# A change to a kernel

A Trainium2 kernel in raw Bass. Each change is traced through the code before it is run; then its result is given, and at the end why.

## The inputs

From the reference program:

~~~python
kernel_name = 'mk_xattn_ffn_d1_seqx_r2_e02f20'
~~~

The reference program's inputs, by name, type and shape:

~~~text
x: float32 [4, 1024, 1024]
ctx_512: float32 [4, 1024, 256]
L0_xattn_W0: float32 [8, 256, 128]
L0_xattn_a_self0: float32 [8, 128]
L0_xattn_a_neigh0: float32 [8, 128]
L0_xattn_b0: float32 [8, 128]
L0_xattn_W1: float32 [8, 1024, 128]
L0_xattn_a_self1: float32 [8, 128]
L0_xattn_a_neigh1: float32 [8, 128]
L0_xattn_b1: float32 [8, 128]
L0_ffn_Wr: float32 [1024, 1]
L0_ffn_br: float32 [1]
L0_ffn_W1: float32 [1024, 4096]
L0_ffn_b1: float32 [4096]
L0_ffn_W2: float32 [4096, 1024]
L0_ffn_b2: float32 [1024]
~~~

## The kernel

This version passes the check below. Parts that the changes do not touch are left out, as marked.

~~~python
from contextlib import ExitStack
import concourse.bass as bass
from concourse import mybir
F32 = mybir.dt.float32
F32R = mybir.dt.float32r
I32 = mybir.dt.int32
U32 = mybir.dt.uint32
ALU = mybir.AluOpType
ACT = mybir.ActivationFunctionType
AX = mybir.AxisListType
P = 128
B, N, D = 4, 1024, 1024
FI = 256
H, FO = 8, 128
FF = 4096
TOP = N // 8
NT = N // P
KI = FI // P
KD = D // P
HALF = 512
NV = 5
GROUP = 256
GT = GROUP // P
CAP = N // 2
CT = CAP // P
NQ = CAP // GROUP
SLOTS = 2 * CT
GS = 2 * GT
NF = FF // P
FG = 4
MASK = -1.0e10
LRELU = 0.2
EPS = 1e-5
RSQRT_MAGIC = float(0x5F3759DF)
# ... lines 35 to 43 stand in the diff
class Count:
    def __init__(self, sem):
        self.sem, self.base, self.n, self.loops = sem, 0, 0, []
    def inc(self, instruction):
        self.n += 1
        return instruction.then_inc(self.sem, 1)
    def value(self):
        return self.base + self.n
    def enter(self, i, first, each):
        self.loops.append((self.base, self.n, each))
        self.base, self.n = (i - first) * each + (self.base + self.n), 0
    def leave(self, turns):
        self.base, n, each = self.loops.pop()
        assert self.n == each, (self.n, each)
        self.n = n + turns * each
def rsqrt(dve, step, v, y, t):
    step(dve.tensor_scalar(y.bitcast(I32), v.bitcast(I32), -0.5, RSQRT_MAGIC, ALU.mult, ALU.add))
    for _ in range(4):
        step(dve.tensor_tensor(t, y, v, ALU.mult))
        step(dve.tensor_tensor(t, t, y, ALU.mult))
        step(dve.tensor_scalar(t, t, -0.5, 1.5, ALU.mult, ALU.add))
        step(dve.tensor_tensor(y, y, t, ALU.mult))
def make_constants(sb, sem):
    k = Names()
    k.ident = sb("ident", [P, P])
    k.ones = sb("ones", [P, P])
    k.below = sb("below", [P, P])
    k.slot_i = sb("slot_i", [P, P], I32)
    k.slot = sb("slot", [P, P])
    k.row_i = sb("row_i", [P, NT], I32)
    k.row = sb("row", [P, NT])
    pool_made, dve_made = sem("pool_made"), sem("dve_made")
    def pool(e):
        e.memset(k.ident[:], 1.0).then_inc(pool_made, 1)
        e.memset(k.ones[:], 1.0).then_inc(pool_made, 1)
        e.memset(k.below[:], 1.0).then_inc(pool_made, 1)
        e.wait_ge(pool_made, 3)
        e.affine_select(out=k.ident[:], in_=k.ident[:], compare_op=ALU.is_equal, fill=0.0, base=0,
                        pattern=[[1, P]], channel_multiplier=-1).then_inc(pool_made, 1)
        e.affine_select(out=k.below[:], in_=k.below[:], compare_op=ALU.is_gt, fill=0.0, base=0,
                        pattern=[[-1, P]], channel_multiplier=1).then_inc(pool_made, 1)
        e.iota(k.slot_i[:], [[1, P]], base=0, channel_multiplier=0).then_inc(pool_made, 1)
        e.iota(k.row_i[:], [[P, NT]], base=0, channel_multiplier=1).then_inc(pool_made, 1)
    k.pool = pool
    def dve(e):
        e.wait_ge(pool_made, 7)
        e.tensor_copy(k.slot[:], k.slot_i[:]).then_inc(dve_made, 1)
        e.tensor_copy(k.row[:], k.row_i[:]).then_inc(dve_made, 1)
        e.wait_ge(dve_made, 2)
    k.dve = dve
    def pe(e):
        e.wait_ge(dve_made, 2)
    k.pe = pe
    return k
def make_ending(nc, sb, big, late, sem, k, a, out, feat_dram, ps):
    s = Names()
    s.index = sb("index", [P, NT], U32)
    s.row = sb("row_now", [P, NT])
    s.wr_sum = sb("wr_sum", [P, 1])
    s.br = sb("br", [P, 1])
    s.bn = sb("bn", [P, 2, 2, 6])
    s.stats = sb("stats", [P, NT, 2])
    s.dot = sb("dot", [P, NT])
    s.var = sb("var", [P, NT])
    s.rstd = sb("rstd", [P, NT])
    s.tmp = sb("tmp", [P, NT])
# ... lines 110 to 116 stand in the diff
    s.token = sb("token", [P, B, 2], U32)
    s.weight = sb("weight", [P, B])
    with ExitStack() as place:
        s.w2s = [late(place, "fw2_hi", [P, FG, D], F32R), late(place, "fw2_lo", [P, FG, D], F32R)]
    s.x1 = big("x1", [P, NT, D])
    s.xin = big("xin", [P, 2, D])
    s.wr = big("wr", [P, D])
    s.diag = big("diag", [P, NT, P])
    spread_ps = ps[:, 5:7].rearrange("p a b -> p (a b)")
    s.products = spread_ps
    counted = s.diag[:].rearrange("p t c -> p (t c)")
    pick_ps = ps[:, 7, 0:NV]
    s.x_in = [sem("x_in0"), sem("x_in1")]
    s.feat_in = sem("feat_in")
    s.x1_made = sem("x1_made")
    s.base_made = sem("base_made")
    s.base_out = sem("base_out")
    s.consts_in = sem("consts_in")
    s.diag_made = sem("diag_made")
    s.spread = sem("spread")
    s.onehot_made = sem("onehot_made")
    s.picked = sem("picked")
    s.v = Count(sem("dve_step"))
    def done(ins):
        s.v.inc(ins)
        nc.vector.wait_ge(s.v.sem, s.v.value())
    s.done = done
    def sp_consts(e):
        e.dma_start(s.wr[:], a.wr.to_broadcast([P, D])).then_inc(s.consts_in, 16)
        e.dma_start(s.br[:], a.br.rearrange("(a o) -> a o", a=1).to_broadcast([P, 1])).then_inc(s.consts_in, 16)
    s.sp_consts = sp_consts
    def dve_consts(e):
        e.wait_ge(s.consts_in, 32)
        done(e.reduce_sum(s.wr_sum[:], s.wr[:], axis=AX.X))
        done(e.memset(s.ranks[:], 0.0))
        done(e.tensor_copy(s.row[:], k.row[:]))
    s.dve_consts = dve_consts
    def sp_tile(e, b, t, first=False):
        if not first:
            e.wait_ge(s.x1_made, b * NT + t - 1)
        e.dma_start(s.xin[:, t % 2], a.x[bass.ds((b * NT + t) * P, P), :]).then_inc(s.x_in[t % 2], 16)
    s.sp_tile = sp_tile
# ... lines 159 to 168 left out
    def dve_tile(e, b, t):
        e.wait_ge(s.x1_made, b * NT + t + 1)
        for h in range(2):
            s.v.inc(e.bn_stats(s.bn[:, t % 2, h], s.x1[:, t, h * HALF:(h + 1) * HALF]))
        e.wait_ge(s.v.sem, s.v.value())
        s.v.inc(e.tensor_tensor_reduce(out=s.products, in0=s.x1[:, t], in1=s.wr[:], scale=1.0, scalar=0.0,
                                       op0=ALU.mult, op1=ALU.add, accum_out=s.dot[:, t:t + 1]))
        done(e.bn_aggr(s.stats[:, t], s.bn[:, t % 2].rearrange("p h s -> p (h s)")))
    s.dve_tile = dve_tile
    def dve_norm(e, b):
# ... lines 179 to 183 left out
        done(e.tensor_scalar(s.shift[:], s.tmp[:], -1.0, -1.0, ALU.mult, ALU.add))
        done(e.tensor_scalar(s.tmp[:], mean, s.wr_sum[:, 0:1], -1.0, ALU.mult, ALU.mult))
        done(e.tensor_tensor(s.tmp[:], s.tmp[:], s.dot[:], ALU.add))
        done(e.tensor_tensor(s.tmp[:], s.tmp[:], s.rstd[:], ALU.mult))
        done(e.tensor_scalar(s.values[:, :, 1], s.tmp[:], s.br[:, 0:1], None, ALU.add))
        s.v.inc(e.tensor_copy(s.values[:, :, 0], s.row[:]))
        s.v.inc(e.tensor_copy(s.values[:, :, 2], s.index[:]))
        s.v.inc(e.tensor_copy(s.values[:, :, 3], mean))
        s.v.inc(e.tensor_copy(s.values[:, :, 4], s.rstd[:]))
        e.wait_ge(s.v.sem, s.v.value())
        done(e.tensor_scalar(s.row[:], s.row[:], float(N), None, ALU.add))
        for t in range(NT):
            e.tensor_scalar(s.diag[:, t], k.ident[:], s.values[:, t, 1:2], None, ALU.mult).then_inc(s.diag_made, 1)
    s.dve_norm = dve_norm
    def act_base(e, b, t):
        e.wait_ge(s.diag_made, b * NT + NT)
        e.activation(s.x1[:, t], s.x1[:, t], ACT.Identity, scale=s.scale[:, t:t + 1],
                     bias=s.shift[:, t:t + 1]).then_inc(s.base_made, 1)
    s.act_base = act_base
    def sp_base(e, b, t):
        e.wait_ge(s.base_made, b * NT + t + 1)
        e.dma_start(out[bass.ds((b * NT + t) * P, P), :], s.x1[:, t]).then_inc(s.base_out, 16)
    s.sp_base = sp_base
    def pe_spread(e, b):
        e.wait_ge(s.diag_made, b * NT + NT)
        for t in range(NT):
            ins = e.matmul(spread_ps[:, t * P:(t + 1) * P], k.ones[:], s.diag[:, t], start=True, stop=True)
        ins.then_inc(s.spread, 1)
    s.pe_spread = pe_spread
    def dve_rank(e, b, t):
        if t == 0:
            e.wait_ge(s.spread, b + 1)
        own, at = s.values[:, t, 1:2], t * P
# ... lines 217 to 229 stand in the diff
        for t in range(NT):
            e.tensor_scalar(s.diag[:, t], k.slot[:], s.rank[:, t:t + 1], None,
                            ALU.is_equal).then_inc(s.onehot_made, 1)
    s.dve_onehot = dve_onehot
    def pe_pick(e, b):
        e.wait_ge(s.onehot_made, b * NT + NT)
        for t in range(NT):
            ins = e.matmul(pick_ps, s.diag[:, t], s.values[:, t], start=(t == 0), stop=(t == NT - 1))
        ins.then_inc(s.picked, 1)
    s.pe_pick = pe_pick
    def dve_chosen(e, b):
        e.wait_ge(s.picked, b + 1)
        done(e.tensor_copy(s.chosen[:, bass.ds(b * NV, NV)], pick_ps))
    s.dve_chosen = dve_chosen
    return s
def make_ffn(nc, big, sem, k, s, a, out, feat_dram, ps):
    f = Names()
    NTOK = B * TOP
    NO = 2 * B
    NGRP = NF // FG
    fx = big("fx", [P, B, D])
    acc = fx
    rows = big("rows", [P, B, D])
    fxT = [big("fxT_hi", [P, KD, NTOK], F32R), big("fxT_lo", [P, KD, NTOK], F32R)]
    w1 = big("fw1", [P, FG, KD, P])
    w1s = [big("fw1_hi", [P, 2, KD, P], F32R), big("fw1_lo", [P, 2, KD, P], F32R)]
    w2 = big("fw2", [P, FG, D])
    hid = big("hid", [P, 2, NTOK])
    hids = [big("hid_hi", [P, FG, NTOK], F32R), big("hid_lo", [P, FG, NTOK], F32R)]
    b2 = big("fb2", [P, D])
    w2s = s.w2s
    b1 = big("fb1", [P, NF])
    wl = big("wl", [P, P])
# ... lines 263 to 315 left out
    def dve_tokens(e):
        done(e.memset(wl[:], 0.0))
        for b in range(B):
            v.inc(e.tensor_copy(s.token[:, b, 0:1], s.chosen[:, b * NV:b * NV + 1]))
            v.inc(e.tensor_copy(s.token[:, b, 1:2], s.chosen[:, b * NV + 2:b * NV + 3]))
            e.wait_ge(v.sem, v.value())
            e.tensor_copy(wl[:, b:b + 1], s.chosen[:, b * NV + 1:b * NV + 2]).then_inc(tok_made, 1)
    def dve_rows(e, b):
        e.wait_ge(tok_in, 32 * B)
        at = b * NV
        done(e.tensor_tensor(rows[:, b], rows[:, b], fx[:, b], ALU.add))
        done(e.tensor_scalar(fx[:, b], rows[:, b], s.chosen[:, at + 3:at + 4], s.chosen[:, at + 4:at + 5],
# ... lines 328 to 335 left out
    def dve(e):
# ... lines 337 to 356 left out
        for b in range(B):
            v.inc(e.tensor_copy(acc[:, b], b2[:]))
# ... lines 359 to 364 left out
        def turn(i, first=False, last=False):
# ... lines 366 to 375 left out
            if not last:
# ... lines 377 to 385 left out
        turn(0, first=True)
        with e.Fori(1, NGRP - 1) as i:
            turn(i)
        turn(NGRP - 1, last=True)
# ... lines 390 to 394 left out
    def act(e):
        def w1_high(i, j, first=False):
# ... lines 397 to 400 left out
        w1_high(0, 0, first=True)
        w1_high(0, 1, first=True)
# ... lines 403 to 408 left out
        e.activation(wl[:], ps[:, 4, 0:P], ACT.Exp, bias=soft[:, 1:2], accum_out=soft[:, 2:3]).then_inc(wl_exp, 1)
        e.wait_ge(bias_in, 32)
        e.wait_ge(s.base_out, B * NT * 16)
        def turn(i, first=False, last=False):
# ... lines 413 to 426 left out
            if not last:
                for j in range(2):
                    w1_high(i + 1, j)
        def b1c(i, j):
            return b1[:, i * FG + j:i * FG + j + 1] if isinstance(i, int) else b1[:, bass.ds(i * FG + j, 1)]
        turn(0, first=True)
        with e.Fori(1, NGRP - 1) as i:
            turn(i)
        turn(NGRP - 1, last=True)
    f.act = act
    def pe(e):
# ... lines 438 to 443 left out
                e.wait_ge(fx_lo, q - 3)
            for c in range(4):
                ins = e.transpose(ps[:, q % 4, c * P:(c + 1) * P], fx[:, b, (c0 + c) * P:(c0 + c + 1) * P], k.ident[:])
            ins.then_inc(fx_turned, 1)
        e.wait_ge(wl_soft, 2)
        e.matmul(ps[:, 4, 0:B], wl[:], k.ident[:, 0:B], start=True, stop=True).then_inc(wl_back, 1)
        e.wait_ge(fx_lo, NO)
        def turn(i, first):
            for j in range(FG):
                c = i * FG + j
                e.wait_ge(w1_lo, c + 1)
                if not (first and j < 2):
                    e.wait_ge(gelu, c - 1)
                for kk in range(KD):
                    for n, (w, x) in enumerate(PARTS):
                        ins = e.matmul(ps[:, j % 2], w1s[w][:, j % 2, kk], fxT[x][:, kk],
                                       start=(kk == 0 and n == 0), stop=(kk == KD - 1 and n == 2))
                ins.then_inc(up_made, 1)
            for o in range(NO):
                b, h = o // 2, o % 2
                if not (first and o < 2):
                    e.wait_ge(added, i * NO + o - 1)
                for j in range(FG):
                    if o == 0:
                        e.wait_ge(w2_lo, i * FG + j + 1)
                        e.wait_ge(hid_lo, i * FG + j + 1)
                    for n, (w, x) in enumerate(PARTS):
                        ins = e.matmul(ps[:, 2 + o % 2], hids[w][:, j, b * P:(b + 1) * P],
                                       w2s[x][:, j, h * HALF:(h + 1) * HALF],
                                       start=(j == 0 and n == 0), stop=(j == FG - 1 and n == 2))
                ins.then_inc(down_made, 1)
        groups(e, turn)
    f.pe = pe
    return f
# ... lines 478 to 486 stand in the diff
    with ExitStack() as ctx:
        def sem(name):
            return ctx.enter_context(nc.semaphore(name))
        def maker(stack):
            return lambda name, shape, dt=F32: stack.enter_context(nc.sbuf_tensor(name, shape, dt))
        def late(stack, name, shape, dt):
            return stack.enter_context(nc.sbuf_tensor(name, shape, dt))
        ps = ctx.enter_context(nc.psum_tensor("ps", [P, 8, HALF], F32))
        small = maker(ctx)
        k = make_constants(small, sem)
        b0 = small("b0", [P, H])
        att_sq = small("att_sq", [P, FO])
        bounds = small("bounds", [P, P])
        total = small("total", [P, 2])
        q = small("q", [P, 16])
        lead_sq = small("lead_sq", [P, NT])
        top = small("top", [P, NT, 8])
        top_at = small("top_at", [P, NT, 8], U32)
        lead_row = small("lead_row", [P, 1])
        argmax_f = small("argmax_f", [P, NT])
        argmax = small("argmax", [P, NT], U32)
        argmax_own = small("argmax_own", [P, NT], U32)
        twice = small("twice", [P, NT], U32)
        twice_f = small("twice_f", [P, NT])
        twice_row = small("twice_row", [P, NT], U32)
        bits = small("bits", [P, 2, NT], U32)
        parts = small("parts", [P, 2, NT])
        first_row = small("first_row", [P, 1])
        first_slot = small("first_slot", [P, 1])
        upper = small("upper", [P, NT, NT])
        present = small("present", [P, NT + 1])
        place = small("place", [P, NT + 1])
        place_i = small("place_i", [P, NT], U32)
# ... lines 520 to 534 left out
        with ExitStack() as layers:
            big = maker(layers)
            w0s = [big("w0_hi", [P, KI, D], F32R), big("w0_lo", [P, KI, D], F32R)]
            w1s = [big("w1_hi", [P, KD, D], F32R), big("w1_lo", [P, KD, D], F32R)]
# ... lines 539 to 541 left out
            cs = big("cs", [P, 2 * FI])
            cxT = [big("cxT_hi", [P, KI, GROUP], F32R), big("cxT_lo", [P, KI, GROUP], F32R)]
            hT = [big("hT_hi", [P, 2, KD, GROUP], F32R), big("hT_lo", [P, 2, KD, GROUP], F32R)]
# ... lines 545 to 547 left out
            xa = big("xa", [P, 2, D])
# ... lines 549 to 551 left out
        att = cs[0:2 * H, 0:2 * FO].rearrange("p (l o) -> p l o", l=2)
# ... lines 553 to 565 left out
        l1_made, l1_acts, y_made = sem("l1_made"), sem("l1_acts"), sem("y_made")
        y_out = [sem("y_out0"), sem("y_out1")]
        xa_in = [sem("xa_in0"), sem("xa_in1")]
        xa_read, xa_squared, argmax_made, argmax_out = sem("xa_read"), sem("xa_squared"), sem("argmax_made"), sem("argmax_out")
        index_in, bound_made, bound_spread = sem("index_in"), sem("bound_made"), sem("bound_spread_made")
        def over_graphs(e, body):
# ... lines 572 to 574 left out
            body(B - 1, last=True)
        def pe_turn(e, b, gq, first=False):
# ... lines 577 to 585 left out
        def act_turned(e, g, first=False):
            e.wait_ge(cx_turned, g + 1)
            if not first:
                e.wait_ge(l0_made, g * KD)
# ... lines 590 to 594 left out
        def sp_square(e, n, first=False):
            if not first:
                e.wait_ge(cs_squared, n)
            e.dma_start(cs[:].rearrange("p (r f) -> p r f", r=2),
                        a.ctx[bass.ds(n * (2 * P), 2 * P), :].rearrange("(r p) f -> p r f", p=P)).then_inc(cs_in, 16)
        def act_square(e, n):
            e.wait_ge(cs_in, (n + 1) * 16)
            column = ctx_sq[:, n:n + 1] if isinstance(n, int) else ctx_sq[:, bass.ds(n, 1)]
            e.activation(cs[:], cs[:], ACT.Square, accum_out=column).then_inc(cs_squared, 1)
        def pe_layer0(e, g, c):
            n = g * KD + c
            if c == 0:
                e.wait_ge(cx_lo, g + 1)
            if not (isinstance(n, int) and n < 2):
# ... lines 609 to 614 left out
        def act_layer0(e, g, c):
            n = g * KD + c
            e.wait_ge(l0_made, n + 1)
            if not (isinstance(n, int) and n < 2):
                e.wait_ge(h_sum, n - 1)
            if not (isinstance(n, int) and n < 4):
# ... lines 621 to 624 left out
        def dve_layer0(e, g, c, u):
            n = g * KD + c
# ... lines 627 to 629 left out
        def act_high0(e, g, c, u):
            e.wait_ge(h_sum, g * KD + c + 1)
            if not (isinstance(g, int) and g < 2):
                e.wait_ge(l1_made, (g - 1) * GS)
            e.activation(hT[0][:, u, c], exp0[:, c % 4], ACT.Copy, bias=-1.0).then_inc(h_high, 1)
        def dve_low0(e, g, c, u):
            e.wait_ge(h_high, g * KD + c + 1)
            e.scalar_tensor_tensor(out=hT[1][:, u, c], in0=exp0[:, c % 4], scalar=-1.0,
                                   in1=hT[0][:, u, c].bitcast(F32), op0=ALU.add,
                                   op1=ALU.subtract).then_inc(h_lo, 1)
        def pe_layer1(e, b, S):
            g, r, h, u = b * NQ + S // GS, S // 2 % GT, S % 2, S // GS % 2
            n = b * SLOTS + S
            if S % GS == 0:
                e.wait_ge(h_lo, (g + 1) * KD)
            if not (isinstance(n, int) and n < 2):
                e.wait_ge(l1_acts, 2 * (n - 1))
            z = ps[:, 2 + h]
            cols = slice(h * HALF, (h + 1) * HALF)
            e.matmul(z, b1_rows[:], b1s[:, cols], start=True, stop=False)
            for kk in range(KD):
                for i, (w, x) in enumerate(PARTS):
                    ins = e.matmul(z, hT[w][:, u, kk, r * P:(r + 1) * P], w1s[x][:, kk, cols], start=False,
                                   stop=(kk == KD - 1 and i == 2))
            ins.then_inc(l1_made, 1)
        def act_layer1(e, b, S):
            n, h, r = b * SLOTS + S, S % 2, S // 2
            e.wait_ge(l1_made, n + 1)
            if not (isinstance(n, int) and n < 2):
                e.wait_ge(y_made, n - 1)
            e.activation(relu1[:, h], ps[:, 2 + h], ACT.Relu).then_inc(l1_acts, 1)
            if not (isinstance(b, int) and b * CT + r < 2):
                e.wait_ge(y_out[r % 2], b * (CT // 2 * 16) + r // 2 * 16)
            e.activation(y[:, r % 2, h * HALF:(h + 1) * HALF], ps[:, 2 + h], ACT.Exp).then_inc(l1_acts, 1)
        def dve_layer1(e, b, S):
            n, h, r = b * SLOTS + S, S % 2, S // 2
            e.wait_ge(l1_acts, 2 * (n + 1))
            yh = y[:, r % 2, h * HALF:(h + 1) * HALF]
            e.scalar_tensor_tensor(out=yh, in0=yh, scalar=1.0, in1=relu1[:, h], op0=ALU.min,
                                   op1=ALU.add).then_inc(y_made, 1)
        def sp_rows(e, b, r):
            e.wait_ge(y_made, b * SLOTS + 2 * r + 2)
            e.dma_start(rows_dram[bass.ds((b * CT + r) * P, P), :], y[:, r % 2].bitcast(U32)).then_inc(y_out[r % 2], 16)
# ... lines 673 to 678 stand in the diff
            x = xa[:, t % 2]
            v.inc(e.tensor_copy(l_first[:, t:t + 1], x[:, 0:1]))
            done(e.max(top[:, t], x))
# ... lines 682 to 689 stand in the diff
                e.wait_ge(argmax_out, b * 16)
                e.wait_ge(index_in, b * (NT * 16))
            v.inc(e.tensor_copy(argmax_own[:], top_at[:, :, 0]))
            done(e.tensor_copy(argmax_f[:], top_at[:, :, 0]))
            done(e.tensor_scalar(argmax_f[:], argmax_f[:], lead_row[:, 0:1], None, ALU.add))
            v.inc(e.tensor_scalar(lead_row[:], lead_row[:], float(N), None, ALU.add))
            e.tensor_copy(argmax[:], argmax_f[:]).then_inc(argmax_made, 1)
            e.wait_ge(v.sem, v.value())
        def dve_leads(e, b):
            e.wait_ge(xa_squared, b * NT + NT)
            e.wait_ge(v.sem, v.value())
            first_max = top[:, :, 0]
            done(e.tensor_scalar(l_var[:], lead_sq[:], 1.0 / D, EPS, ALU.mult, ALU.add))
            rsqrt(e, done, l_var[:], l_rstd[:], l_tmp[:])
            done(e.scalar_tensor_tensor(out=l_gap[:], in0=first_max, scalar=ROUNDINGS, in1=l_gap[:],
                                        op0=ALU.mult, op1=ALU.add))
            done(e.tensor_tensor(l_gap[:], l_gap[:], l_rstd[:], ALU.mult))
            done(e.tensor_reduce(l_far[:], l_gap[:], AX.X, ALU.max))
            done(e.tensor_tensor(lead_max[:], lead_max[:], l_far[:], ALU.max))
        def sp_argmax(e, b):
            e.wait_ge(argmax_made, b + 1)
            with nc.allow_non_contiguous_dma(reason="4 KB of row numbers"):
                e.dma_start(argmax_dram[bass.ds(b * N, N), :].rearrange("(t p) o -> p (t o)", p=P),
                            argmax_own[:]).then_inc(argmax_out, 16)
        def pool_step(e, first=False):
            if not first:
                e.wait_ge(pool_steps.sem, pool_steps.value())
            pool_steps.inc(e.tensor_tensor(pool_mark[:], k.ones[:, 0:1], k.ones[:, 0:1], ALU.mult))
        def pool_twice(e, b, first=False):
            e.wait_ge(argmax_out, (b + 1) * 16)
            if not first:
                e.wait_ge(pairs_made, b * (2 * NT))
            pool_step(e, first)
# ... lines 723 to 726 left out
        def split_7(e, x, to):
            v.inc(e.tensor_scalar(bits[:, 0], x, P - 1, None, ALU.bitwise_and))
            done(e.tensor_scalar(bits[:, 1], x, 7, None, ALU.logical_shift_right))
            done(e.tensor_copy(to, bits[:]))
        def dve_pairs(e, b, first=False):
# ... lines 732 to 736 left out
            v.inc(e.tensor_copy(twice_row[:], twice_f[:]))
            split_7(e, twice[:], parts[:])
            for t in range(NT):
                e.tensor_scalar(s.diag[:, t], k.slot[:], parts[:, 0, t:t + 1], None, ALU.is_equal).then_inc(pairs_made, 1)
                e.tensor_scalar(upper[:, t], k.slot[:, 0:NT], parts[:, 1, t:t + 1], None,
                                ALU.is_equal).then_inc(pairs_made, 1)
# ... lines 743 to 757 left out
        def dve_place(e, b, first=False):
# ... lines 759 to 761 left out
            v.inc(e.tensor_scalar(wanted[:], k.row[:], first_row[:, 0:1], None, ALU.add))
            done(e.tensor_copy(place[:], place_ps))
            v.inc(e.tensor_tensor(most[:], most[:], place[:, NT:NT + 1], ALU.max))
            v.inc(e.tensor_scalar(first_row[:], first_row[:], float(N), None, ALU.add))
            v.inc(e.tensor_tensor(wanted[:], wanted[:], present[:, 0:NT], ALU.mult))
            v.inc(e.tensor_copy(place_i[:], place[:, 0:NT]))
            done(e.tensor_scalar(place_f[:], place[:, 0:NT], float(CAP - 1), None, ALU.min))
            done(e.tensor_scalar(place_f[:], place_f[:], first_slot[:, 0:1], None, ALU.add))
            v.inc(e.tensor_scalar(first_slot[:], first_slot[:], float(CAP), None, ALU.add))
            e.tensor_copy(place_out[:], place_f[:]).then_inc(table_made, 1)
            split_7(e, place_i[:], parts[:])
            for t in range(NT):
                e.tensor_scalar(s.diag[:, t], k.slot[:], parts[:, 0, t:t + 1], None, ALU.is_equal).then_inc(list_ready, 1)
                e.tensor_scalar(listed_rows[:, t], k.slot[:, 0:CT], parts[:, 1, t:t + 1], wanted[:, t:t + 1],
                                ALU.is_equal, ALU.mult).then_inc(list_ready, 1)
# ... lines 777 to 786 left out
        def dve_list(e, b, first=False):
# ... lines 788 to 791 left out
        def pool_rows(e, b, first=False):
# ... lines 793 to 812 left out
        def dve_bound_weights(e, i):
            part = w0s[0][:, i] if i < KI else w1s[0][:, :, (i - KI) * FO:(i - KI + 1) * FO]
            part = part.bitcast(F32)
            junk = s.products if i < KI else s.products.rearrange("p (c o) -> p c o", c=KD)
            col = Q_W0 + i if i < KI else Q_W1 + i - KI
            done(e.tensor_tensor_reduce(out=junk, in0=part, in1=part, scale=1.0, scalar=0.0, op0=ALU.mult,
                                        op1=ALU.add, accum_out=bounds[:, col:col + 1]))
        def dve_bound_rest(e):
            done(e.tensor_tensor_reduce(out=q[:, 0:H], in0=b0[:], in1=b0[:], scale=1.0, scalar=0.0, op0=ALU.mult,
                                        op1=ALU.add, accum_out=bounds[:, Q_B0:Q_B0 + 1]))
            for i, col in enumerate((Q_A0, Q_A1)):
                done(e.tensor_tensor_reduce(out=att_sq[0:2 * H], in0=att[:, i], in1=att[:, i], scale=1.0, scalar=0.0,
                                            op0=ALU.mult, op1=ALU.add, accum_out=bounds[0:2 * H, col:col + 1]))
        def dve_verdict(e):
# ... lines 827 to 832 left out
            v.inc(e.reduce_sum(total[:, 0:1], ps[:, 4, 0:P], axis=AX.X))
            done(e.tensor_reduce(total[:, 1:2], ps[:, 4, 0:P], AX.X, ALU.max))
            v.inc(e.tensor_scalar(spread[:, 0], k.ident[:], total[:, 0:1], None, ALU.mult))
# ... lines 836 to 864 left out
        def pe_verdict(e):
            e.wait_ge(bound_made, 1)
            e.matmul(ps[:, 4, 0:P], bounds[:], k.ident[:], start=True, stop=True).then_inc(bound_spread, 1)
            e.wait_ge(bound_made, 2)
            e.matmul(ps[:, 4, 0:P], k.ones[:], spread[:, 0], start=True, stop=True)
            e.matmul(ps[:, 4, P:2 * P], k.ones[:], spread[:, 1], start=True, stop=True).then_inc(bound_spread, 1)
        block = ctx.enter_context(nc.Block())
        @block.sync
        def _(e):
            for c in range(KI):
                e.dma_start(w0_raw[:, c].rearrange("p (h o) -> p h o", h=H), a.w0[:, c]).then_inc(w_in[0], 16)
            for n in range(2):
                sp_lead(e, n, first=True, par=n)
            e.wait_ge(b1_zero, 1)
            for row in (0, 32):
                e.dma_start(b1_raw[row:row + 1], a.b1).then_inc(b1_in, 16)
            with nc.allow_non_contiguous_dma(reason="the bias by partition, 4 KB"):
                e.dma_start(b0[:], a.b0.rearrange("h o -> o h")).then_inc(b0_in, 16)
            for n in range(2, NT):
                sp_lead(e, n, par=n % 2)
            for c in range(KD):
                e.dma_start(w1_raw[:, c].rearrange("p (h o) -> p h o", h=H), a.w1[:, c]
                            ).then_inc(w_in[1 + c // (KD // 2)], 16)
                if c == 1:
                    sp_argmax(e, 0)
            s.sp_consts(e)
            sp_places(e, 0)
            def graph(b, first=False, last=False):
                for S in range(SLOTS):
                    if S in LEAD_AT and not last:
                        for t in LEAD_AT[S]:
                            sp_lead(e, (b + 1) * NT + t, par=t % 2)
                    if S == 0 and first:
# ... lines 898 to 907 stand in the diff
                        e.wait_ge(cs_squared, B * NT // 2)
                        for i, src in enumerate((a.as0, a.an0, a.as1, a.an1)):
                            e.dma_start(att[i % 2 * H:(i % 2 + 1) * H, i // 2], src).then_inc(att_in, 16)
                    if S == ARGMAX_AT and not last:
                        sp_argmax(e, b + 1)
# ... lines 913 to 918 stand in the diff
                        sp_rows(e, b, S // 2)
                if not first:
                    for t in BASE_AT[SLOTS - 1]:
                        s.sp_base(e, b - 1, t)
            over_graphs(e, graph)
            for t in range(2, NT):
                s.sp_tile(e, B - 1, t)
            for t in range(NT):
                s.sp_base(e, B - 1, t)
            f.sp(e)
        @block.gpsimd
        def _(e):
            def gather(b):
                for par in y_out:
                    e.wait_ge(par, (b + 1) * (CT // 2 * 16))
                e.wait_ge(index_moved, b + 1)
                e.wait_ge(w1_lo, KD)
                e.wait_ge(w1_hi, KD)
                pool_step(e)
                for t in range(NT):
                    s.pool_gather(e, b, t)
                for t in range(NT):
                    s.pool_add(e, b, t)
            def graph(b, first=False, last=False):
                if not first:
                    gather(b - 1)
                if not last:
                    pool_twice(e, b + 1)
                    pool_rows(e, b + 1)
                if not first:
                    e.wait_ge(s.base_out, b * (NT * 16))
            k.pool(e)
            pool_twice(e, 0, first=True)
# ... lines 952 to 957 left out
            graph(B - 1, last=True)
# ... lines 959 to 961 left out
        def _(e):
            v.inc(e.memset(bounds[:], 0.0))
            v.inc(e.memset(lead_max[:], MASK))
            v.inc(e.memset(lead_row[:], 0.0))
            v.inc(e.memset(first_row[:], 0.0))
            v.inc(e.memset(first_slot[:], 0.0))
            v.inc(e.memset(present[:], 0.0))
            v.inc(e.memset(most[:], 0.0))
            done(e.memset(s.same[:], 0.0))
            e.memset(b1_raw, 0.0).then_inc(b1_zero, 1)
            for row in (0, 32):
                done(e.memset(s.same[row:row + 1], 1.0))
            done(e.tensor_copy(b1_rows[:], s.same[:]))
            k.dve(e)
            for c in range(KI):
                e.wait_ge(w0_hi, c + 1)
                e.tensor_tensor(w0s[1][:, c], w0_raw[:, c], w0s[0][:, c].bitcast(F32), ALU.subtract).then_inc(w0_lo, 1)
            e.wait_ge(b1_made, 1)
            e.tensor_tensor(b1s[32:33], b1_raw[32:33], b1s[32:33].bitcast(F32), ALU.subtract).then_inc(b1_made, 1)
            e.wait_ge(b1_made, 2)
            for t in range(NT):
                dve_lead(e, 0, t)
            dve_argmax(e, 0, first=True)
            dve_leads(e, 0)
            def w1_low(c):
                e.wait_ge(w1_hi, c + 1)
                e.tensor_tensor(w1s[1][:, c], w1_raw[:, c], w1s[0][:, c].bitcast(F32), ALU.subtract).then_inc(w1_lo, 1)
            w1_low(0)
            w1_low(1)
            dve_pairs(e, 0, first=True)
            w1_low(2)
            dve_present(e, 0)
            w1_low(3)
            dve_place(e, 0, first=True)
            w1_low(4)
            dve_list(e, 0, first=True)
            for c in range(5, KD):
                w1_low(c)
            dve_turned(e, 0)
            for c in range(KD):
                dve_layer0(e, 0, c, 0)
                dve_low0(e, 0, c, 0)
            s.dve_consts(e)
# ... lines 1005 to 1011 stand in the diff
                    tiles = () if first else TILE_AT.get(S, ())
                    if S == 0:
                        dve_turned(e, b * NQ + 1)
                    chunks(b * NQ + 1, CHUNKS_G1.get(S, ()), 1)
                    if not last:
                        for t in LEAD_AT.get(S, ()):
                            dve_lead(e, b + 1, t)
                        if S == ARGMAX_AT:
                            dve_argmax(e, b + 1)
                        if S == LEADS_AT:
                            dve_leads(e, b + 1)
                        if S == ROWS_AT:
                            dve_pairs(e, b + 1)
                            if tiles:
                                s.dve_tile(e, b - 1, tiles[0])
                            dve_present(e, b + 1)
                            if tiles:
                                s.dve_tile(e, b - 1, tiles[1])
                            dve_place(e, b + 1)
                            if tiles:
                                s.dve_tile(e, b - 1, tiles[2])
                            dve_list(e, b + 1)
                            tiles = tiles[3:]
                        if S == min(CHUNKS_NEXT_G0):
                            dve_turned(e, b * NQ + 2)
                        chunks(b * NQ + 2, CHUNKS_NEXT_G0.get(S, ()), 0)
                    for t in tiles:
                        s.dve_tile(e, b - 1, t)
                    if S == NORM_AT:
                        if not first:
                            s.dve_norm(e, b - 1)
                        dve_move_index(e, b)
                    if S == RANK_AT and not first:
# ... lines 1045 to 1054 left out
            with e.Fori(1, B - 1) as b:
                v.enter(b, 1, LOOP_STEPS)
                graph(b)
                v.leave(B - 2)
            graph(B - 1, last=True)
# ... lines 1060 to 1064 left out
                s.dve_rank(e, B - 1, t)
            s.dve_onehot(e, B - 1)
            s.dve_chosen(e, B - 1)
            f.dve(e)
        @block.scalar
        def _(e):
            e.wait_ge(w_in[0], KI * 16)
            for c in range(KI):
                e.activation(w0s[0][:, c], w0_raw[:, c], ACT.Copy).then_inc(w0_hi, 1)
            e.wait_ge(b1_in, 32)
            e.activation(b1s[:], b1_raw, ACT.Copy).then_inc(b1_made, 1)
            for t in range(NT):
                act_squares(e, 0, t)
            for c in range(KD):
                e.wait_ge(w_in[1 + c // (KD // 2)], KD // 2 * 16)
                e.activation(w1s[0][:, c], w1_raw[:, c], ACT.Copy).then_inc(w1_hi, 1)
            act_turned(e, 0, first=True)
            e.wait_ge(b0_in, 16)
            for c in range(KD):
                act_layer0(e, 0, c)
                act_high0(e, 0, c, 0)
            def chunks(g, cs, u):
                for c in cs:
                    act_layer0(e, g, c)
                    if c > cs[0]:
                        act_high0(e, g, c - 1, u)
                for c in cs[-1:]:
                    act_high0(e, g, c, u)
            def graph(b, first=False, last=False):
                for S in range(SLOTS):
                    if S == 0:
                        act_turned(e, b * NQ + 1)
                    chunks(b * NQ + 1, CHUNKS_G1.get(S, ()), 1)
                    if not last:
# ... lines 1099 to 1108 stand in the diff
                        for t in BASE_AT.get(S, ()):
                            s.act_base(e, b - 1, t)
            over_graphs(e, graph)
            for t in range(NT):
                s.act_base(e, B - 1, t)
            f.act(e)
        @block.tensor
        def _(e):
            def choose(b):
                pe_count(e, b)
                pe_place(e, b)
                pe_list(e, b)
            k.pe(e)
            choose(0)
            pe_turn(e, 0, 0, first=True)
            e.wait_ge(w0_lo, KI)
            for c in range(KD):
                pe_layer0(e, 0, c)
            e.wait_ge(b1_made, 2)
            e.wait_ge(w1_lo, KD)
            def graph(b, first=False, last=False):
                for S in range(SLOTS):
                    if S == 0:
                        pe_turn(e, b, 1)
# ... lines 1133 to 1145 stand in the diff
                        if S == RANK_AT:
                            s.pe_pick(e, b - 1)
            over_graphs(e, graph)
            pe_verdict(e)
            s.pe_spread(e, B - 1)
            s.pe_pick(e, B - 1)
            f.pe(e)
def build_full(nc, a, out, rows_dram, flag):
    mask_dram = nc.dram_tensor("mask", (B * N, N), F32, kind="Internal").ap()
    hidden_dram = nc.dram_tensor("hidden", (B * N, D), F32, kind="Internal").ap()
    rows_f32 = nc.dram_tensor("full_rows", (B * N, D), U32, kind="Internal").ap()
    with ExitStack() as ctx:
        def sem(name):
            return ctx.enter_context(nc.semaphore(name + "_full"))
        def maker(stack):
            return lambda name, shape, dt=F32: stack.enter_context(nc.sbuf_tensor(name + "_full", shape, dt))
        def late(stack, name, shape, dt):
            return stack.enter_context(nc.sbuf_tensor(name + "_full", shape, dt))
        ps = ctx.enter_context(nc.psum_tensor("ps_full", [P, 8, HALF], F32))
        small = maker(ctx)
        k = make_constants(small, sem)
        bn, stats = small("m_bn", [P, 2, 6]), small("m_stats", [P, 2])
        var, rstd, tmp = small("m_var", [P, 1]), small("m_rstd", [P, 1]), small("m_tmp", [P, 1])
        own, top, low = small("own", [P, 1]), small("row_max", [P, 1]), small("row_max_neg", [P, 1])
        total, inverse = small("row_sum", [P, 1]), small("row_inv", [P, 1])
        self_all, neigh_all = small("self_all", [P, NT, H]), small("neigh_all", [P, NT, H])
        self_tile, neigh_tile = small("self_tile", [P, H]), small("neigh_tile", [P, H])
        self_head, neigh_head = small("self_head", [P, NT]), small("neigh_head", [P, NT])
        s = make_ending(nc, small, small, late, sem, k, a, out, rows_f32, ps)
        v, done = s.v, s.done
        with ExitStack() as layers:
            big = maker(layers)
            w = big("w", [P, KD, D])
            a_self, a_neigh, bias = big("a_self", [P, D]), big("a_neigh", [P, D]), big("bias", [P, D])
            rows_in = big("rows_in", [P, D])
            rows_T = big("rows_T", [P, KD, P])
# ... lines 1182 to 1198 left out
        LAYERS = [
            (KI, a.ctx, a.w0, a.as0, a.an0, a.b0, hidden_dram),
            (KD, hidden_dram, a.w1, a.as1, a.an1, a.b1h, rows_f32.bitcast(F32)),
# ... lines 1202 to 1222 left out
        def _(e):
            def program(e):
# ... lines 1225 to 1244 left out
                for t in range(2):
                    s.sp_tile(e, 0, t, first=True)
                def graph(b, last=False):
                    for t in range(2, NT if last else NT + 2):
                        s.sp_tile(e, b, t)
# ... lines 1250 to 1253 left out
                graph(B - 1, last=True)
# ... lines 1255 to 1271 left out
        def _(e):
            def mask_tile(n):
# ... lines 1274 to 1276 left out
                v.inc(e.tensor_copy(top[:], mask[:, 0:1]))
# ... lines 1278 to 1284 left out
            def program(e):
# ... lines 1286 to 1288 left out
                with e.Fori(0, B * NT) as n:
                    v.enter(n, 0, MASK_STEPS)
# ... lines 1291 to 1293 left out
                for L, (K, *_) in enumerate(LAYERS):
                    weights += K + 3
                    e.wait_ge(w_in, weights * 16)
                    def tile(b, t, n):
# ... lines 1298 to 1302 left out
                        v.inc(e.tensor_copy(feat[:, bass.ds(t * D, D)], feat_tile[:]))
# ... lines 1304 to 1321 left out
                    def row(b, h, t, n):
                        e.wait_ge(h_spread, (L * B * H + b * H) + h + 1)
                        e.wait_ge(t_in, (n + 1) * 16)
                        done(e.tensor_copy(own[:], self_head[:, bass.ds(t, 1)]))
                        done(e.tensor_scalar(score[:], neigh_ps, own[:, 0:1], None, ALU.add))
# ... lines 1327 to 1343 left out
                    with e.Fori(0, B) as b:
                        v.enter(b, 0, LAYER_STEPS)
                        with e.Fori(0, NT) as t:
                            v.enter(t, 0, FEAT_STEPS)
                            tile(b, t, (L * B * NT + b * NT) + t)
                            v.leave(NT)
                        with e.Fori(0, H) as h:
                            v.enter(h, 0, HEAD_STEPS + NT * ROW_STEPS)
                            n = (L * B * H + b * H) + h
                            head(b, h, n)
                            assert v.n == HEAD_STEPS, v.n
                            with e.Fori(0, NT) as t:
                                v.enter(t, 0, ROW_STEPS)
# ... lines 1357 to 1373 left out
                with e.Fori(1, B) as b:
                    v.enter(b, 1, END_STEPS)
# ... lines 1376 to 1380 left out
        def _(e):
            def program(e):
                def row(b, h, t, n):
                    e.wait_ge(t_scores, n + 1)
                    e.activation(prob[:], score[:], ACT.Exp, bias=low[:, 0:1], accum_out=total[:]).then_inc(t_probs, 1)
# ... lines 1386 to 1470 left out
~~~

## The check

Each version is built for the chip and then run in the instruction-level simulator with its race detector on. The run must end, and the outputs must be finite and agree with the reference within bounds. A version can fail by a data race, a semaphore race, a deadlock, NaN or inf, wrong values, a read of memory that it has not written, or a refusal by the build. The simulator fills memory that was never written with NaN and refuses most reads of bytes that still belong to an earlier tile. The race detector takes semaphore waits and drains, with what follows from them, as order. Queue order serves between TensorE's matmuls and transposes, except in the row-tile case below; on another engine it does not order a compute instruction's write after an earlier compute instruction's read, whatever the distance. It also counts as data races, when nothing orders them, two engines on one PSUM bank and 32-partition quadrant, reads included; two matmuls from different row tiles of one tiling mode into one bank and quadrant; and two Pool instructions in which different Q7 cores both read or both write the same 16 partitions, the cores being counted from each operand's start partition. A wait on an engine's compute instruction covers its earlier compute instructions. Most reads of SBUF or PSUM bytes last written under another tensor's name are refused, padding included.

## Change 1, to the kernel above

~~~diff
--- before.py
+++ after.py
@@ -35,9 +35,9 @@
 PARTS = [(0, 0), (0, 1), (1, 0)]
 ROUNDINGS = 6.5e-7
 UNDERFLOW = 200.0
-LOOP_STEPS = 162
+LOOP_STEPS = 155
 POOL_STEPS = 4
-MASK_STEPS, FEAT_STEPS, HEAD_STEPS, ROW_STEPS, END_STEPS = 24, 8, 11, 8, 94
+MASK_STEPS, FEAT_STEPS, HEAD_STEPS, ROW_STEPS, END_STEPS = 24, 8, 11, 8, 87
 LAYER_STEPS = NT * FEAT_STEPS + H * (HEAD_STEPS + NT * ROW_STEPS)
 class Names:
     pass
@@ -110,7 +110,7 @@
     s.scale = sb("scale", [P, NT])
     s.shift = sb("shift", [P, NT])
     s.values = sb("values", [P, NT, NV])
-    s.ranks = sb("ranks", [P, NT, 4])
+    s.ranks = sb("ranks", [P, NT, 3])
     s.rank = sb("rank", [P, NT])
     s.same = sb("same", [P, P])
     s.chosen = sb("chosen", [P, B * NV])
@@ -217,13 +217,10 @@
         if t:
             s.v.inc(e.tensor_scalar(counted[:, 0:at], spread_ps[:, 0:at], own, 0.0, ALU.is_ge, ALU.add,
                                     accum_out=s.ranks[:, t, 0:1]))
-        if t < NT - 1:
-            s.v.inc(e.tensor_scalar(counted[:, at + P:], spread_ps[:, at + P:], own, 0.0, ALU.is_gt, ALU.add,
-                                    accum_out=s.ranks[:, t, 1:2]))
-        s.v.inc(e.tensor_scalar(counted[:, at:at + P], spread_ps[:, at:at + P], own, 0.0, ALU.is_gt, ALU.add,
-                                accum_out=s.ranks[:, t, 2:3]))
+        s.v.inc(e.tensor_scalar(counted[:, at:], spread_ps[:, at:], own, 0.0, ALU.is_gt, ALU.add,
+                                accum_out=s.ranks[:, t, 1:2]))
         done(e.scalar_tensor_tensor(out=s.same[:], in0=spread_ps[:, at:at + P], scalar=own, in1=k.below[:],
-                                    op0=ALU.is_equal, op1=ALU.mult, accum_out=s.ranks[:, t, 3:4]))
+                                    op0=ALU.is_equal, op1=ALU.mult, accum_out=s.ranks[:, t, 2:3]))
     s.dve_rank = dve_rank
     def dve_onehot(e, b):
         done(e.reduce_sum(s.rank[:], s.ranks[:], axis=AX.X))
@@ -478,9 +475,10 @@
 def build_lead(nc, a, out, rows_dram, argmax_dram, place_dram, flag):
     LEAD_AT = {S: (2 * S, 2 * S + 1) for S in range(NT // 2)}
     CHUNKS_G1 = {1: range(0, 3), 2: range(3, 6), 3: range(6, KD)}
-    CHUNKS_NEXT_G0 = {6: range(0, 4), 7: range(4, KD)}
+    CHUNKS_NEXT_G0 = {6: range(KD)}
     ARGMAX_AT, LEADS_AT, ROWS_AT = 3, 4, 5
     TILE_AT = {4: range(0, 4), 5: range(4, NT)}
+    LOAD_AT = {2 + i: (2 * i, 2 * i + 1) for i in range(NT // 2)}
     NORM_AT, RANK_AT = 6, 7
     BASE_AT = {6: range(0, 4), 7: range(4, NT)}
     Q_W0, Q_B0, Q_W1, Q_CTX, Q_A0, Q_A1, Q_LEAD = 0, 2, 3, 11, 12, 13, 14
@@ -673,6 +671,7 @@
         def sp_lead(e, n, first=False, par=0):
             if not first:
                 e.wait_ge(xa_squared, n - 1)
+                e.wait_ge(xa_read, n - 1)
             e.dma_start(xa[:, par], a.x[bass.ds(n * P, P), :]).then_inc(xa_in[par], 16)
         def dve_lead(e, b, t):
             e.wait_ge(xa_in[t % 2], b * (NT // 2 * 16) + (t // 2 + 1) * 16)
@@ -682,8 +681,10 @@
             v.inc(e.tensor_tensor(l_gap[:, t:t + 1], top[:, t, 1:2], top[:, t, 0:1], ALU.subtract))
             e.max_index(top_at[:, t], top[:, t], x).then_inc(xa_read, 1)
         def act_squares(e, b, t):
-            e.wait_ge(xa_read, b * NT + t + 1)
-            e.activation(xa[:, t % 2], xa[:, t % 2], ACT.Square, accum_out=lead_sq[:, t:t + 1]).then_inc(xa_squared, 1)
+            e.wait_ge(xa_in[t % 2], b * (NT // 2 * 16) + (t // 2 + 1) * 16)
+            if not (isinstance(b, int) and b + t == 0):
+                e.wait_ge(xa_squared, b * NT + t)
+            e.activation(s.products, xa[:, t % 2], ACT.Square, accum_out=lead_sq[:, t:t + 1]).then_inc(xa_squared, 1)
         def dve_argmax(e, b, first=False):
             e.wait_ge(xa_read, b * NT + NT)
             if not first:
@@ -898,10 +899,6 @@
                         e.wait_ge(w0_lo, KI)
                         for t in range(2):
                             s.sp_tile(e, 0, t, first=True)
-                    if not first:
-                        for t in range(S * NT // SLOTS * 2, (S * NT // SLOTS + 1) * 2):
-                            if t < NT:
-                                s.sp_tile(e, b - 1, t + 2)
                     if S < NT // 2:
                         sp_square(e, b * (NT // 2) + S, first=first and S == 0)
                     if S == NT // 2 and last:
@@ -913,6 +910,8 @@
                     if S == ROWS_AT and not last:
                         sp_places(e, b + 1)
                     if not first:
+                        for t in LOAD_AT.get(S, ()):
+                            s.sp_tile(e, b - 1, t + 2)
                         for t in BASE_AT.get(S - 1, ()):
                             s.sp_base(e, b - 1, t)
                     if S % 2:
@@ -1005,7 +1004,9 @@
             def chunks(g, cs, u):
                 for c in cs:
                     dve_layer0(e, g, c, u)
-                for c in cs:
+                    if c > cs[0]:
+                        dve_low0(e, g, c - 1, u)
+                for c in cs[-1:]:
                     dve_low0(e, g, c, u)
             def graph(b, first=False, last=False):
                 for S in range(SLOTS):
@@ -1099,10 +1100,12 @@
                         if S == min(CHUNKS_NEXT_G0):
                             act_turned(e, b * NQ + 2)
                         chunks(b * NQ + 2, CHUNKS_NEXT_G0.get(S, ()), 0)
+                    if not last and S in LEAD_AT:
+                        if S == 0 and not first:
+                            e.wait_ge(s.picked, b)
+                        for t in LEAD_AT[S]:
+                            act_squares(e, b + 1, t)
                     act_layer1(e, b, S)
-                    if not last:
-                        for t in LEAD_AT.get(S, ()):
-                            act_squares(e, b + 1, t)
                     if S < NT // 2:
                         act_square(e, b * (NT // 2) + S)
                     if not first:
@@ -1133,13 +1136,13 @@
                     for c in CHUNKS_G1.get(S, ()):
                         pe_layer0(e, b * NQ + 1, c)
                     if not last:
-                        if S == ROWS_AT:
-                            choose(b + 1)
                         if S == min(CHUNKS_NEXT_G0):
                             pe_turn(e, b + 1, 0)
                         for c in CHUNKS_NEXT_G0.get(S, ()):
                             pe_layer0(e, b * NQ + 2, c)
                     pe_layer1(e, b, S)
+                    if S == ROWS_AT and not last:
+                        choose(b + 1)
                     if not first:
                         if S == NORM_AT:
                             s.pe_spread(e, b - 1)
~~~

### Trace

1. The diff, hunk by hunk.
 - `LOOP_STEPS` goes 162→155 and `END_STEPS` 94→87 (DVE step counts).
 - `s.ranks` goes from [P,NT,4] to [P,NT,3].
 - `dve_rank`: two `is_gt` counts merge into one over `[at:]`. It touches `counted` (`s.diag`), `spread_ps` (PSUM banks 5 and 6) and `ranks`.
 - `CHUNKS_NEXT_G0` puts all 8 chunks at slot 6. `LOAD_AT` is new, {2..5}.
 - `sp_lead` gains a wait on `xa_read`.
 - `act_squares` waits on `xa_in` and `xa_squared` and writes `s.products` (banks 5 and 6) instead of `xa`.
 - SP: `sp_tile` moves to `LOAD_AT`, before `sp_base`.
 - DVE `chunks` interleaves `dve_low0` with `dve_layer0`.
 - ACT: the squares move before `act_layer1`, with `e.wait_ge(s.picked, b)` at slot 0.
 - PE: `choose(b + 1)` moves after `pe_layer1`.

2. Step counts. `dve_rank` formerly counted 7 (`is_ge`, t≥1) + 7 (`is_gt` after) + 8 + 8 = 30 per graph. It now counts 7 + 8 + 8 = 23. The difference of 7 matches 162−155 and 94−87, so the assertion in `leave` stays consistent.

3. `ranks`. Columns 0, 1 and 2 are written; column 0 at t=0 stays at the `memset` zero from `dve_consts`. `reduce_sum(s.rank[:], s.ranks[:], axis=AX.X)` sums three. Does the merged range count the same elements? `[at:]` with `is_gt` equals the own block plus the later blocks, both `is_gt` before. The count agrees. At t=0 the merged instruction covers 1024 columns of banks 5 and 6, the width of `spread_ps`.

4. The `xa` buffers. Tile n overwrites tile n−2. `wait_ge(xa_squared, n - 1)` and `wait_ge(xa_read, n - 1)` say that tiles 0..n−2 are finished by ACT and DVE. For n=2 both need 1, so tile 0 is released by both readers. ACT and DVE now only read `xa`; two readers of SBUF do not conflict.

5. `act_squares` loads. For b=0, t=0 the wait is `xa_in0 ≥ 16`; for t=2 it is 32; for b=1, t=0 it is 4·16+16 = 80. These match five increments of 16. The `xa_squared` wait of b·8+t orders the ACT writes of `s.products` one after another. PSUM is a legal 4-byte output for ACT.

6. Who else uses banks 5 and 6? `dve_tile` writes `s.products` at slots 4 and 5. `dve_leads` at slot 4 runs first and waits `xa_squared ≥ (b+1)·8+8`, so the squares of slots 0–3 are complete. `pe_spread` at slot 6 waits `diag_made`, which follows `dve_norm` on DVE after that wait. In the last graph there are no squares. `dve_bound_weights` also writes `s.products`; its calls are in lines left out, so its order against the squares of graph 0 stays open.

7. The next hazard is the reverse one: squares of graph b against `dve_rank` of the graph before. Is the `picked` wait correct in number? `pe_pick(b)` ends in `ins.then_inc(s.picked, 1)`, the only increment, and `dve_chosen(b)` waits `b + 1`, so after `pe_pick(x)` the value is x+1. PE calls `s.pe_pick(e, b - 1)` in graph b under `if not first`, at `S == RANK_AT`, which is 7.
 - Graph 0: no pick; `picked` = 0 at its end.
 - Graph 1: slot 7 runs `pe_pick(0)`, giving 1.
 - Graph 2: slot 7 runs `pe_pick(1)`, giving 2.
 - Graph 3: `pe_pick(2)`, then `pe_pick(3)` after the graphs.
 On entry to graph b the completed picks number b−1. ACT in graph 1, slot 0, executes `e.wait_ge(s.picked, b)` with b=1 and needs 1 while 0 is held. The increment it needs is at slot 7 of the same graph.

8. Can PE reach slot 7 of graph 1 while ACT stands at slot 0? ACT's wait precedes `act_layer1(e, b, S)` at S=0, so `l1_acts` has only graph 0's 8 slots × 2 = 16 increments. PE in graph 1:
 - S=0: n=8, `wait_ge(l1_acts, 2 * (n - 1))` needs 14: met.
 - S=1: n=9 needs 16: met, if the layer-0 chunks before it get that far.
 - S=2: n=10 needs 18: never met, as ACT is stopped.
 PE therefore cannot reach slot 7 and cannot issue `pe_pick(0)`.

9. Could another path free ACT? DVE at slot 0 of graph 1 runs `dve_layer1`, which waits `l1_acts ≥ 2·(8+1) = 18`; it stops too, so `dve_norm(0)` and `dve_onehot(0)` are not reached, and `pe_pick(0)` also needs `onehot_made ≥ 8`. ACT's queue is strict FIFO by the Trainium skill's TensorE page, so nothing behind the wait passes it. The cycle closes: ACT waits on PE's pick, PE and DVE wait on ACT's layer-1 activations. Is graph 1 certainly not `first`? The loop in DVE is `Fori(1, B - 1)`, graphs 1 and 2, and `over_graphs` ends with `body(B - 1, last=True)`; graph 1 is neither first nor last, so the wait is issued.

10. Remaining places. Interleaved `chunks` on DVE: `dve_layer0(c)` then `dve_low0(c-1)` mirrors ACT's `act_layer0(c)` then `act_high0(c-1)`, so no wait turns backwards. `choose` after `pe_layer1` at slot 5: n needs `l1_acts` through slot 3 only, which DVE's `dve_pairs` at slot 5 does not hold back. `sp_tile` in `LOAD_AT`: slots 2–5 load tiles 2–9; each waits on `x1_made`, raised by pool work of graph b−1's rows, ahead of `dve_tile`'s use at slots 4 and 5.

11. Weighing. The cycle of steps 7–9 is certain on every schedule and occurs in graph 1. The one open place earlier is the unseen position of `dve_bound_weights` against the squares in graph 0, on which no printed line gives evidence of a fault. The forecast is a hang, ACT waiting for `picked ≥ 1` with only 0 reachable.

Verdict before the run: it deadlocks (chance of passing: 3 in 100).

### Result

The version deadlocked.

~~~text
DeadlockException: Deadlock detected!
simulate(): machine quiescent with 18 timeline(s) still parked — deadlock:
  Core 0: ACT waits for PE, PE waits for ACT.
  The program has branches, so an instruction said to be still to come may never run.
  Core 0: ACT is stuck at I-9407 (FusedRegOps, just before kernel.py:687): picked (Sem112) is 0 and must be >= 1. PE I-5369 (Matmult, kernel.py:234) would add 1, but comes 329 instructions after I-4943, where PE is stuck; 2 more instructions would add to it.
  Core 0: PE is stuck at I-4943 (Matmult, kernel.py:610): l0_acts (Sem176) is 48 and must be >= 50. ACT I-3750 (Activation, kernel.py:621) would add
~~~

## Trying a fix

Steps 7 to 9 found this: ACT needs `picked` 1 and has 0. PE stops already in slot 1's chunks, at `l0_acts` 48 of 50; the message is cut there. Squares in graph b need ranking b-2 finished, so the count is `b - 1`.

~~~diff
--- before.py
+++ after.py
@@ -1103,5 +1103,5 @@
                     if not last and S in LEAD_AT:
                         if S == 0 and not first:
-                            e.wait_ge(s.picked, b)
+                            e.wait_ge(s.picked, b - 1)
                         for t in LEAD_AT[S]:
                             act_squares(e, b + 1, t)
~~~

Graph 1 then needs 0 picks and graph 2 needs 1, which PE issues in slot 7 of graph 1. That pick waits for `onehot_made`, behind every `dve_rank` read of banks 5 and 6, so the order is kept and the cycle opens. The new risk is graph 1, if the left-out calls of `dve_bound_weights` stand late in graph 0: their order before its squares is not traced here. A pass is more likely than not. Chance of passing: 77 in 100.

The patched version passed the check.

The run confirms that graph 1 no longer stops at `picked` and that no race was found; the patched version was not run on a chip. It cures the fault and gives up no part of the change. In graph 1 the wait for 0 holds nothing back. That PE stopped in "slot 1's chunks" rests on the left-out wait of `pe_layer0` and is only likely. The other hunks were not tested alone.

## Why change 1 failed

The deciding rule, a wait whose increment depends on the waiting engine's own later instructions, comes from the code and the message. Before the change the squares were written in place into `xa`, away from banks 5 and 6, so ACT needed no wait on a pick. A chip would hang too (not run): the Trainium skill's TensorE page gives ACT strict FIFO, and its page on debugging hangs lists unsatisfiable waits.

The trace in hindsight. Step 7 decided it, with steps 8 and 9 closing the cycle. Step 9 is false in one clause: it has PE wait on ACT's layer-1 activations, but the message has PE wait on `l0_acts`, ACT's layer-0 activations; the cycle stands. Its stop of DVE rests on a call of `dve_layer1` in left-out lines, and the printed message does not show where DVE stopped. Step 8 takes PE to S=2, "n=10 needs 18", but hedged that S=1 is met only "if the layer-0 chunks before it get that far"; PE stops inside `pe_layer0`, likely in those very chunks and so one slot sooner. The recounts hold: 30 to 23 steps, and `l1_acts` 16 against 18. Step 6 left `dve_bound_weights` open on left-out lines; the patched version has the same squares and passed, so that doubt is settled in the simulator only. Step 10's source of `x1_made` also rested on left-out lines.

To carry over. When a cross-engine wait is added inside a pipelined loop, count the increments available when a trip reaches it, the first trip included, and check that no increment still needed depends on work that the waiting engine does only after the wait.
